# A change to a kernel

A Trainium2 kernel in raw Bass. Each change is traced through the code before it is run; then its result is given, and at the end why.

## The inputs

From the reference program:

~~~python
kernel_name = 'mk_adaln_ffn_d2_seqx_r8_3db213'
~~~

The reference program's inputs, by name, type and shape:

~~~text
x: float32 [128, 32, 256]
itok_B_0_7: int32 [128]
fside_8xS_0: float32 [8, 32]
itok_B_0_6: int32 [128]
L0_cond_weights: float32 [8, 32, 32]
L0_ffn_gate_w: float32 [8, 256]
L0_ffn_w1: float32 [8, 176, 256]
L0_ffn_w2: float32 [8, 256, 176]
L0_ffn_w3: float32 [8, 176, 256]
L0_ffn_sw1: float32 [352, 256]
L0_ffn_sw2: float32 [256, 352]
L0_ffn_sw3: float32 [352, 256]
L1_cond_W: float32 [256, 256]
L1_cond_A: float32 [8, 16, 256]
L1_cond_Bm: float32 [8, 256, 16]
L1_cond_scalings: float32 [8]
L1_ffn_w_gating: float32 [2, 256, 1024]
L1_ffn_w_linear: float32 [1024, 256]
~~~

## The kernel

This version passes the check below. Parts that the changes do not touch are left out, as marked.

~~~python
from contextlib import ExitStack
import numpy as np
import concourse.bass as bass
from concourse import mybir
F32 = mybir.dt.float32
F32R = mybir.dt.float32r
BF16 = mybir.dt.bfloat16
F16 = mybir.dt.float16
F8 = mybir.dt.float8e4
I32 = mybir.dt.int32
ALU = mybir.AluOpType
ACT = mybir.ActivationFunctionType
AX = mybir.AxisListType
P = 128
BATCH, CH, D = 128, 32, 256
TOK = BATCH * CH
TILES = TOK // P
GT = 4
GTOK = GT * P
GROUPS = TILES // GT
BPT = P // CH
E, INNER = 8, 176
SHARED = 2 * INNER
REST = INNER - P
LO_AT = 64
COLS = 32
HALF = GROUPS // 2
SC = 118
SCH = [(0, SC), (SC, SC), (2 * SC, SHARED - 2 * SC)]
KC = D // P
HID = 1024
HC = HID // P
SLOT_TILES = 2 * TILES + E
PAIRS = SLOT_TILES // 2
USED_TILES = 2 * TILES + E - 1
WORDS = SLOT_TILES // 8
W_STEPS = PAIRS // 2 - 2
WG_COLS = KC * 2 * HID // W_STEPS
WL_COLS = HC * D // W_STEPS
L1_PARTS = 4
WARM = 22
EARLY = GROUPS - 2
ENTRIES = 2 * TILES
# ... lines 44 to 50 stand in the diff
C_TOKEN = C_PACK + SLOT_TILES
C_COLS = C_TOKEN + TILES
MIDDLE = TOK // 2
FP8_MAX = 240.0
LAST = ((0, 2, 6), (2, 3, 4), (3, 4, 5))
def tiles_of(i):
    return min(2, USED_TILES - 2 * i)
def adaln_ffn(nc, front_in, pick_in, adapters, consts, table, x, gate, sw13, sw2, rw13, rw2, l1w, scal, wgate, wlin, out, kept, slots_out):
    x_t = x.rearrange("(g j p) f -> g p j f", j=GT, p=P)
    out_t = out.rearrange("(g j p) f -> g p j f", j=GT, p=P)
    kept_t = kept.rearrange("(g j p) f -> g p j f", j=GT, p=P)
    slots_out_t = slots_out.rearrange("(t p) f -> p t f", p=P)
    ctx = ExitStack()
    with ctx:
        base = [(nc.sbuf_base + 63) // 64 * 64]
        def at(name, shape, dt, place=None):
            place = base if place is None else place
            size = int(np.prod(shape[1:])) * mybir.dt.size(dt)
            t = nc.alloc_sbuf_tensor_at(name, shape, dt, offset=place[0])
            place[0] += (size + 63) // 64 * 64
            return t
        def sem(name):
# ... lines 73 to 100 left out
        assert early[0] <= base[0], (early[0], base[0])
# ... lines 102 to 106 left out
        after_routed = base[0]
        w13raw = at("w13raw", [P, E, KC * SHARED], F32, [after_routed - 8 * 2 * D * E - 4 * KC * SHARED * E])
        w2raw = at("w2raw", [P, E, 2 * D], F32, [after_routed - 4 * 2 * D * E])
        xt_at = base[0]
        xtT = at("xtT", [P, GROUPS - 1, KC, GTOK], F32)
        pf = [xt_at]
        places = at("places", [P, ENTRIES, SLOT_TILES], F16, pf)
        lanes_rest = at("lanes_rest", [P, ENTRIES - FIRST_LANES, P], F16, pf)
        assert pf[0] <= xt_at + 16 * KC * GTOK, pf
        xtL = at("xtL", [P, GROUPS - 2, KC, GTOK], F32R, [xt_at])
        rings_at = base[0]
        hidden_at = rings_at + 4 * GT * D
        top_at = (nc.sbuf_usable_end - 8 * (KC * 2 * SHARED + 3 * D)) // 64 * 64
        top = [top_at]
        sw13h = at("sw13h", [P, KC, 2 * SHARED], F32R, top)
        sw13l = at("sw13l", [P, KC, 2 * SHARED], F32R, top)
        sw2h = at("sw2h", [SC, 3, D], F32R, top)
        sw2l = at("sw2l", [SC, 3, D], F32R, top)
        pr = [xt_at]
        l1st = at("l1st", [P, 4, D], F32, pr)
        wgst = at("wgst", [P, 2, WG_COLS], F32, pr)
        wlst = at("wlst", [P, 2, WL_COLS], F32, pr)
# ... lines 129 to 142 stand in the diff
        after_rings = pr[0]
        pc = [after_rings]
        l1h = at("l1h", [P, 4, D], F32R, pc)
        l1l = at("l1l", [P, 4, D], F32R, pc)
        wg8 = at("wg8", [P, KC, 2, HID], F8, pc)
        wl8 = at("wl8", [P, HC, D], F8, pc)
        px = [pc[0]]
        xtL_last = at("xtL_last", [P, KC, GTOK], F32R, [px[0]])
        xtT_last = at("xtT_last", [P, KC, GTOK], F32, px)
        xsh = at("xsh", [P, 2, KC, GTOK], F32R, px)
        assert px[0] <= top_at, (px[0], top_at)
        xtr = at("xtr", [P, GROUPS - 1, GT, D], F32, [rings_at])
        routing_at = rings_at + 4 * (GROUPS - 1) * GT * D
        def xtr_of(g):
            return xtr[:, g] if g < GROUPS - 1 else xtr_last[:, :, :]
        def xT_of(g):
            return xtT[:, g] if g < GROUPS - 1 else xtT_last[:, :, :]
        def x_hi_of(i):
            return xsh[:, i % 2 if i <= EARLY else 0]
        def x_lo_of(i):
            return xtL[:, i] if i < EARLY else xsh[:, 1] if i == EARLY else xtL_last[:, :, :]
        def hidden(name, place):
            return (at("sil" + name, [SC, 2, GTOK], F32, place), at("hsf" + name, [SC, 2, GTOK], F32, place),
                    at("hsh" + name, [SC, 3, GTOK], F32R, place), at("hsl" + name, [SC, 3, GTOK], F32R, place))
        ps_ = [hidden_at]
        hidden_s = hidden("", ps_)
        assert ps_[0] <= routing_at, (ps_[0], routing_at)
        pl = [rings_at]
        hidden_late = hidden("_late", pl)
        assert pl[0] <= rings_at + 40 * GTOK, (pl[0], rings_at)
# ... lines 173 to 201 left out
        assert pq[0] <= pc[0], (pq[0], pc[0])
# ... lines 203 to 210 left out
        xmh = at("xmh", [P, KC, GTOK], F32R, q)
        xml = at("xml", [P, KC, GTOK], F32R, q)
        xaf = at("xaf", [P, GTOK], F32, q)
        xah = at("xah", [P, GTOK], F32R, q)
        xal = at("xal", [P, GTOK], F32R, q)
        h8 = at("h8", [P, 2, KC, GTOK], F8, q)
        gel = at("gel", [P, 2, GTOK], BF16, q)
        ff1 = at("ff1", [P, 2, GTOK], BF16, q)
        actb = at("actb", [P, 4, GTOK], BF16, q)
        act8 = at("act8", [P, HC, GTOK], F8, q)
        ob = at("ob", [P, GT, D], BF16, q)
        fin = at("fin", [P, 2, GT, D], F32, q)
        assert q[0] <= after_routed
        bank = [psum(f"bank{i}", [P, 512]) for i in range(8)]
        S = {}
        def s(name):
            if name not in S:
                S[name] = sem(name)
            return S[name]
        for name in ("ids_in front_in pick_in table_in const_in shapes_in gate_in sw_in hot_ready rows_ready c_link c_prep out_ready bias_made bias_ready "
# ... lines 231 to 234 left out
                     "xr_T xr_hi xr_split up_done silr_ready hr_ready hr_T hr_hi hr_split y_done y_kept "
# ... lines 236 to 243 left out
        xg_in = [sem(f"xg_in{k}") for k in range(GATHERS)]
# ... lines 245 to 249 left out
        ident = cst[:, C_ID:C_ID + P]
        def picks(t0, t1):
            shape = [P, t1 - t0, CH, E]
            return (tabr[:, :, :].unsqueeze(1).broadcast_to(shape),
                    hot[:, t0:t1, :].unsqueeze(2).broadcast_to(shape))
        block = ctx.enter_context(nc.Block())
        @block.sync
        def _(sp):
# ... lines 258 to 296 left out
            for i in range(PAIRS):
                if i % 2 == 0 and i // 2 < W_STEPS:
                    load_step(i // 2)
                sp.wait_ge(s("y_kept"), i + 1)
                n = tiles_of(i)
                sp.dma_start(slots_out_t[:, 2 * i:2 * i + n, :], yr[:, i % 2].rearrange("p (j f) -> p j f", j=2)[:, 0:n]).then_inc(y_out[i % 2], 16)
            for k in range(2):
                sp.wait_ge(y_out[k], 16 * PAIRS // 2)
# ... lines 305 to 314 left out
        def _(pool):
# ... lines 316 to 321 left out
            pool.tensor_scalar(hot_out[:, :], pick[:, 0:BATCH], pick[:, BATCH + CH:BATCH + CH + 1].bitcast(F32),
                              pick[:, BATCH + CH + 1:].bitcast(F32), ALU.is_equal, ALU.mult).then_inc(s("out_ready"), 1)
# ... lines 324 to 338 left out
            for c in range(POOL_PLACES):
# ... lines 340 to 342 left out
                pool.tensor_scalar(places[:, c, :], cst[:, C_J:C_J + SLOT_TILES], placef[:, c:c + 1],
                                   cst[:, C_TOKEN + t:C_TOKEN + t + 1], ALU.is_equal, ALU.mult).then_inc(s("r_places"), 1)
# ... lines 345 to 348 left out
            for i in range(PAIRS):
                if i >= GATHERS:
                    pool.wait_ge(s("xr_T"), i - GATHERS + 1)
                for j in range(tiles_of(i)):
                    pool.indirect_dma_start(out=xg[i % GATHERS][:, j, :], out_offset=None, in_=kept,
                                            in_offset=bass.IndirectOffsetOnAxis(perm[:, 2 * i + j:2 * i + j + 1], 0)
                                            ).then_inc(xg_in[i % GATHERS], 16)
# ... lines 356 to 395 left out
        def _(act):
# ... lines 397 to 407 left out
            def shared_x_hi(i):
# ... lines 409 to 412 left out
                act.activation(x_hi_of(i).rearrange("p a b -> p (a b)"), xT_of(i)[:, :, :].rearrange("p a b -> p (a b)"),
                               ACT.Copy).then_inc(s("xs_hi"), 1)
            def keep_xT(i):
                for c in range(KC):
                    act.wait_ge(s("T_done"), i * KC + c + 1)
                    act.activation(xT_of(i)[:, c, :], bank[6 + c][:, :], ACT.Copy).then_inc(s("xtT_ready"), 1)
            def keep_raw(h):
                act.wait_ge(s("raw_done"), h + 1)
                act.activation(lraw[:, h, :], bank[4 + h][:, 0:P], ACT.Copy).then_inc(s("raw_kept"), 1)
            act.wait_ge(s("bias_made"), 1)
            act.activation(bias[:, :], bank[5][:, 0:TILES], ACT.Copy).then_inc(s("bias_ready"), 1)
# ... lines 424 to 435 left out
            def shared_h_hi(i, c, buffers=hidden_s, first=False):
# ... lines 437 to 441 left out
                act.activation(hsh[0:rows, c, :], hsf[0:rows, b, :], ACT.Copy).then_inc(s("hh_ready"), 1)
# ... lines 443 to 450 left out
            def routed_weight_hi(i):
                act.wait_ge(rw_in[i], 32)
                act.activation(w13h[:, i, :], w13raw[:, i, :], ACT.Copy)
                act.activation(w2h[:, i, :], w2raw[:, i, :], ACT.Copy).then_inc(s("rw_hi"), 1)
# ... lines 455 to 478 left out
            def token_places(c0, c1):
                for c in range(c0, c1):
                    t = c % TILES
                    act.wait_ge(s("r_equal"), c - POOL_PLACES + 1)
                    act.activation(places[:, c, :], places[:, c, :], ACT.Copy, scale=cst[:, C_TOKEN + t:C_TOKEN + t + 1]
                                   ).then_inc(s("r_scaled"), 1)
            shared_act(1)
            shared_x_hi(3)
            routed_weight_hi(3)
            routed_weight_hi(4)
            shared_act(2)
            shared_x_hi(4)
            for e in range(5, E):
                routed_weight_hi(e)
            shared_act(3)
            shared_x_hi(5)
            token_places(28, 36)
            shared_act(4, between=((36, 44), (44, 54), (54, ENTRIES)))
            shared_x_hi(6)
            shared_act(5)
            def routed_x_hi(i, k):
                act.wait_ge(s("xr_T"), i + 1)
                n = tiles_of(i) * KC * P
                act.activation(xgh[:, k, 0:n], bank[3 - k][:, 0:n], ACT.Copy).then_inc(s("xr_hi"), 1)
            def routed_silu(i):
                for j in range(tiles_of(i)):
# ... lines 505 to 515 stand in the diff
                if not first:
                    act.wait_ge(y_out[k], i * 8 - 8 * k)
                n = tiles_of(i) * D
                act.activation(yr[:, k, 0:n], bank[5 + k][:, 0:n], ACT.Copy).then_inc(s("y_kept"), 1)
# ... lines 520 to 541 stand in the diff
            shared_act(EARLY + 1, hidden_late)
            def x_hi(g, first=False):
                act.wait_ge(s("xm_T"), g + 1)
                if not first:
                    act.wait_ge(s("H_done"), g * 2)
                for c in range(KC):
                    act.activation(xmh[:, c, :], bank[4 + c][:, :], ACT.Copy).then_inc(s("xm_hi"), 1)
            def xa_hi(g):
                act.wait_ge(s("xa_m"), g + 1)
                act.activation(xah[:, :], xaf[:, :], ACT.Copy).then_inc(s("xa_hi"), 1)
            def gelu(g, c, first=False):
                b = c % 2
                act.wait_ge(s("gate_done"), g * HC + c + 1)
                if not first or c >= 2:
                    act.wait_ge(s("act_ready"), g * HC + c - 1)
                act.activation(gel[:, b, :], bank[b][:, :], ACT.Gelu_apprx_tanh).then_inc(s("gel_ready"), 1)
                act.wait_ge(s("up2_done"), g * HC + c + 1)
                act.activation(ff1[:, b, :], bank[2 + b][:, :], ACT.Copy).then_inc(s("ff1_ready"), 1)
            def down_out(g, h, first=False):
                act.wait_ge(s("down_done"), g * 2 + h + 1)
                if not first:
                    act.wait_ge(s("fin_ready"), g * 2 - 1 + h)
                act.activation(ob[:, 2 * h:2 * h + 2, :].rearrange("p a b -> p (a b)"), bank[6 + h][:, :],
                               ACT.Copy).then_inc(s("ob_ready"), 1)
            def last_out():
                g = GROUPS - 1
                down_out(g - 1, 1)
                for n, (j0, j1, b) in enumerate(LAST):
                    act.wait_ge(s("fin_ready"), g * 2 - 1 if n == 0 else g * 2)
                    act.wait_ge(s("down_done"), g * 2 + n + 1)
                    act.activation(ob[:, j0:j1, :].rearrange("p a b -> p (a b)"),
                                   bank[b][:, 0:(j1 - j0) * D], ACT.Copy).then_inc(s("ob_ready"), 1)
# ... lines 574 to 592 left out
        def _(dve):
            links = [0]
            def link(ins):
                links[0] += 1
                ins.then_inc(s("c_link"), 1)
                dve.wait_ge(s("c_link"), links[0])
            dve.wait_ge(s("front_in"), 16)
            def one_hot_rows(t0, t1):
                shape = [P, t1 - t0, E]
                dve.tensor_tensor(hot[:, t0:t1, :], front[:, t0:t1].unsqueeze(2).broadcast_to(shape),
                                  front[:, TILES:].bitcast(F32).unsqueeze(1).broadcast_to(shape), ALU.is_equal
# ... lines 604 to 606 left out
            def weigh_rows(t0, t1):
                link(dve.tensor_tensor(prod[:, 0:t1 - t0], *picks(t0, t1), ALU.mult))
# ... lines 609 to 614 left out
            def shared_x_lo(i):
# ... lines 616 to 620 left out
                dve.tensor_tensor(x_lo_of(i).rearrange("p a b -> p (a b)"), xT_of(i)[:, :, :].rearrange("p a b -> p (a b)"),
                                  x_hi_of(i).bitcast(F32).rearrange("p a b -> p (a b)"), ALU.subtract).then_inc(s("xs_split"), 1)
# ... lines 623 to 628 left out
            def shared_weight_lo(k):
                dve.wait_ge(s("sw_hi"), k + 1)
                if k < KC:
                    dve.tensor_tensor(sw13l[:, k, :], swst[:, k * 2 * SHARED:(k + 1) * 2 * SHARED],
                                      sw13h[:, k, :].bitcast(F32), ALU.subtract).then_inc(s("sw_split"), 1)
                else:
                    dve.tensor_tensor(sw2l[:, :, :].rearrange("p a b -> p (a b)"), sw2st[0:SC, :],
                                      sw2h[:, :, :].bitcast(F32).rearrange("p a b -> p (a b)"), ALU.subtract
# ... lines 637 to 650 left out
            dve.tensor_scalar(amask[:, :], idi[:, :], cst[:, C_ADAPTER:C_ADAPTER + 1], scl[:, 0:1],
                              ALU.is_equal, ALU.mult)
# ... lines 653 to 656 left out
            def hidden_mul(i, c, buffers=hidden_s):
# ... lines 658 to 663 left out
                dve.tensor_tensor(hsf[0:rows, b, :], sil[0:rows, b, :], bank[2 + b][0:rows, :],
                                  ALU.mult).then_inc(s("h_ready"), 1)
            def hidden_lo(i, c, buffers=hidden_s):
# ... lines 667 to 669 left out
                dve.tensor_tensor(hsl[0:rows, c, :], hsf[0:rows, b, :], hsh[0:rows, c, :].bitcast(F32),
                                  ALU.subtract).then_inc(s("hs_split"), 1)
# ... lines 672 to 676 left out
            def routed_weight_lo(i):
                dve.wait_ge(s("rw_hi"), i + 1)
                for raw, hi, lo in ((w13raw, w13h, w13l), (w2raw, w2h, w2l)):
                    ins = dve.tensor_tensor(lo[:, i, :], raw[:, i, :], hi[:, i, :].bitcast(F32), ALU.subtract)
                ins.then_inc(s("rw_split"), 1)
            def over_e(v):
                return v.unsqueeze(2).broadcast_to([P, TILES, E])
            desc = cst[:, C_DESC:C_DESC + E].unsqueeze(1).broadcast_to([P, TILES, E])
# ... lines 685 to 688 left out
            def shifted(h):
                dve.wait_ge(s("logit_psum"), h + 1)
                link(dve.tensor_reduce(half(s1, h).rearrange("p (m j) -> p m j", m=HALF), logit(h), AX.X, ALU.max))
                return dve.tensor_tensor(half(r1, h).rearrange("p (m j) e -> p m j e", m=HALF), logit(h),
                                         half(s1, h).rearrange("p (m j) -> p m j", m=HALF).unsqueeze(3).broadcast_to([P, HALF, GT, E]),
                                         ALU.subtract)
# ... lines 695 to 703 left out
            def nearest(hot):
                link(dve.tensor_reduce(s1[:, :], r3[:, :, :], AX.X, ALU.max))
                link(dve.tensor_tensor(hot, r3[:, :, :], over_e(s1[:, :]), ALU.is_equal))
            dve.wait_ge(s("m_sub"), 1)
            link(dve.scalar_tensor_tensor(r3[:, :, :], r1[:, :, :], 0.0, desc, ALU.is_equal, ALU.mult))
            nearest(oh1[:, :, :])
            hidden_mul(0, 1)
            link(dve.scalar_tensor_tensor(r3[:, :, :], oh1[:, :, :], MASKED, r1[:, :, :], ALU.mult, ALU.add))
# ... lines 712 to 715 left out
            link(dve.tensor_tensor(r3[:, :, :], r3[:, :, :], desc, ALU.mult))
            hidden_lo(0, 2)
            nearest(oh2[:, :, :])
            link(dve.tensor_tensor(ohb[:, :, :], oh1[:, :, :].rearrange("p t e -> p e t"), oh2[:, :, :].rearrange("p t e -> p e t"),
                                   ALU.add))
            dve.wait_ge(s("c_prep"), 3)
            dve.tensor_tensor_scan(upto[:, :, :].rearrange("p e t -> p (e t)"), segm[:, :, :].rearrange("p e t -> p (e t)"),
                                   ohb[:, :, :].rearrange("p e t -> p (e t)"), 0.0, ALU.mult, ALU.add).then_inc(s("r_ob"), 1)
# ... lines 724 to 726 left out
            link(dve.tensor_scalar(n1[:, :], bank[4][:, TILES * E:TILES * E + E], float(P - 1), None, ALU.add))
            link(dve.tensor_scalar(n2[:, :], n1[:, :], 7, None, ALU.arith_shift_right))
            link(dve.tensor_copy(nt[:, :], n2[:, :]))
            link(dve.tensor_tensor(nn[:, :, :], nt[:, :].unsqueeze(1).broadcast_to([P, E, E]),
                                   cst[:, C_EXCL:C_EXCL + E * E].rearrange("p (a b) -> p a b", a=E), ALU.mult))
            link(dve.tensor_reduce(start[:, :], nn[:, :, :], AX.X, ALU.add))
# ... lines 733 to 735 left out
            link(dve.scalar_tensor_tensor(r3[:, :, :], start[:, :].unsqueeze(1).broadcast_to([P, TILES, E]), float(P),
                                          bank[4][:, 0:TILES * E].rearrange("p (e t) -> p t e", t=TILES), ALU.mult, ALU.add))
            link(dve.tensor_tensor(r1[:, :, :], r3[:, :, :], oh1[:, :, :], ALU.mult))
            hidden_mul(1, 1)
            link(dve.tensor_tensor(r3[:, :, :], r3[:, :, :], oh2[:, :, :], ALU.mult))
            dve.tensor_reduce(s3[:, 0, :], r1[:, :, :], AX.X, ALU.add)
            hidden_lo(1, 1)
            link(dve.tensor_reduce(s3[:, 1, :], r3[:, :, :], AX.X, ALU.add))
            link(dve.tensor_copy(slot[:, :, :], s3[:, :, :]))
            flat = slot[:, :, :].rearrange("p k t -> p (k t)")
            link(dve.tensor_scalar(placei[:, :], flat, 7, None, ALU.arith_shift_right))
            dve.tensor_copy(placef[:, :], placei[:, :]).then_inc(s("r_digits"), 1)
            hidden_mul(1, 2)
            link(dve.tensor_scalar(lanei[:, :], flat, P - 1, None, ALU.bitwise_and))
# ... lines 750 to 753 left out
            def one_hot_lanes(c0, c1):
                dst = lanes_first[:, c0:c1, :] if c1 <= FIRST_LANES else lanes_rest[:, c0 - FIRST_LANES:c1 - FIRST_LANES, :]
                dve.tensor_tensor(dst, seq[:, :].unsqueeze(1).broadcast_to([P, c1 - c0, P]),
                                  lanef[:, c0:c1].unsqueeze(2).broadcast_to([P, c1 - c0, P]), ALU.is_equal
                                  ).then_inc(s("r_lanes"), c1 - c0)
            def one_hot_places(c0, c1):
                dve.tensor_tensor(places[:, c0:c1, :], seq[:, 0:SLOT_TILES].unsqueeze(1).broadcast_to([P, c1 - c0, SLOT_TILES]),
                                  placeh[:, c0:c1].unsqueeze(2).broadcast_to([P, c1 - c0, SLOT_TILES]), ALU.is_equal
                                  ).then_inc(s("r_equal"), c1 - c0)
            def probability(k, hot):
                link(dve.tensor_tensor(r1[:, :, :], r3[:, :, :], hot, ALU.mult))
                link(dve.tensor_reduce(prob[:, k, :], r1[:, :, :], AX.X, ALU.max))
# ... lines 766 to 769 left out
            link(dve.tensor_reduce(s2[:, :], r2[:, :, :], AX.X, ALU.add))
            link(dve.reciprocal(s1[:, :], s2[:, :]))
            link(dve.tensor_tensor(r3[:, :, :], r2[:, :, :], over_e(s1[:, :]), ALU.mult))
# ... lines 773 to 777 left out
            link(dve.tensor_tensor(te1[:, :, :], cst[0:1, C_J:C_J + SLOT_TILES].unsqueeze(2).broadcast_to([1, SLOT_TILES, E]),
                                   end[0:1, :].unsqueeze(1).broadcast_to([1, SLOT_TILES, E]), ALU.is_ge))
            link(dve.tensor_reduce(te2[:, :], te1[:, :, :], AX.X, ALU.add))
            hidden_lo(2, 2)
            link(dve.tensor_scalar(te3[:, :], te2[:, :], float(E - 1), None, ALU.min))
            link(dve.tensor_tensor(te2[:, :], te3[:, :], cst[0:1, C_PACK:C_PACK + SLOT_TILES], ALU.mult))
            link(dve.tensor_reduce(words[:, :], te2[:, :].rearrange("p (q m) -> p q m", m=8), AX.X, ALU.add))
# ... lines 785 to 814 left out
            one_hot_lanes(FIRST_LANES + 18, ENTRIES)
            hidden_lo(4, 2)
            routed_weight_lo(3)
            hidden_mul(5, 0)
            add_shared(4, [0])
            hidden_lo(5, 0)
            dve.wait_ge(s("r_listed"), 1)
            dve.tensor_scalar(perm[:, :], bank[5][:, 0:SLOT_TILES], float(MIDDLE), None, ALU.add).then_inc(s("r_perm"), 1)
            add_shared(4, [1])
            routed_weight_lo(4)
            hidden_mul(5, 1)
            routed_weight_lo(5)
            hidden_lo(5, 1)
            hidden_mul(5, 2)
            routed_weight_lo(6)
            hidden_lo(5, 2)
            routed_weight_lo(7)
            def routed_x_lo(i, k):
                dve.wait_ge(s("xr_hi"), i + 1)
                n = tiles_of(i) * KC * P
                dve.tensor_tensor(xgl[:, k, 0:n], bank[3 - k][:, 0:n], xgh[:, k, 0:n].bitcast(F32),
                                  ALU.subtract).then_inc(s("xr_split"), 1)
# ... lines 837 to 860 stand in the diff
                dve.wait_ge(st_in[p % 2], 32 * (p // 2 + 1))
                at_g, at_l = p * WG_COLS, p * WL_COLS
                dve.tensor_scalar(wg8[:, :, :, :].rearrange("p a b c -> p (a b c)")[:, at_g:at_g + WG_COLS],
                                  wgst[:, p % 2, :], FP8_MAX, -FP8_MAX, ALU.min, ALU.max, saturate=False)
                dve.tensor_scalar(wl8[:, :, :].rearrange("p a b -> p (a b)")[:, at_l:at_l + WL_COLS],
                                  wlst[:, p % 2, :], FP8_MAX, -FP8_MAX, ALU.min, ALU.max, saturate=False
                                  ).then_inc(s("w_cast"), 1)
            def second_lo(q):
# ... lines 869 to 884 stand in the diff
            add_shared(EARLY)
            def combine_a(g, k, j):
                dve.scalar_tensor_tensor(ga[:, k, j, :], ga[:, k, j, :], prob[:, 0, bass.ds(g * GT + j, 1)],
                                         xres[:, bass.ds(g * GT + j, 1), :].rearrange("p a b -> p (a b)"),
                                         ALU.mult, ALU.add).then_inc(s("comb_a"), 1)
            def combine_b(g, k, j):
                dve.wait_ge(s("comb_a"), g * GT + j + 1)
                dve.scalar_tensor_tensor(xm[:, k, j, :], gb[:, k, j, :], prob[:, 1, bass.ds(g * GT + j, 1)],
                                         ga[:, k, j, :], ALU.mult, ALU.add).then_inc(s("comb_done"), 1)
            def gathered(g, k):
                dve.wait_ge(yg_in[k], g * 64 + 64 * k)
            def x_lo(g):
                for c in range(KC):
                    dve.wait_ge(s("xm_hi"), g * KC + c + 1)
                    dve.tensor_tensor(xml[:, c, :], bank[4 + c][:, :], xmh[:, c, :].bitcast(F32),
                                      ALU.subtract).then_inc(s("xm_split"), 1)
            def xa_mask(g):
                nb = GT * BPT
                dve.wait_ge(s("xa_done"), g + 1)
                dve.tensor_tensor(xaf[:, :].rearrange("p (b c) -> p b c", b=nb), bank[4][:, :].rearrange("p (b c) -> p b c", b=nb),
                                  amask[:, bass.ds(g * nb, nb)].unsqueeze(2).broadcast_to([P, nb, CH]),
                                  ALU.mult).then_inc(s("xa_m"), 1)
            def xa_lo(g):
                dve.wait_ge(s("xa_hi"), g + 1)
                dve.tensor_tensor(xal[:, :], xaf[:, :], xah[:, :].bitcast(F32), ALU.subtract).then_inc(s("xa_split"), 1)
# ... lines 910 to 914 left out
            def gated(g, c, first):
# ... lines 916 to 923 left out
                dve.tensor_tensor(actb[:, c % 4, :], gel[:, b, :], ff1[:, b, :], ALU.mult).then_inc(s("act_ready"), 1)
# ... lines 925 to 990 left out
        def _(pe):
            def three(dst, ah, al, bh, bl, first, last):
                pe.matmul(dst, al, bh, start=first, stop=False, skip_group_check=True)
                pe.matmul(dst, ah, bl, start=False, stop=False, skip_group_check=True)
                return pe.matmul(dst, ah, bh, start=False, stop=last, skip_group_check=True)
# ... lines 996 to 1006 left out
            def transpose_xt(i):
                if i >= 1:
                    pe.wait_ge(s("xtT_ready"), i * 2)
                for b in range(BPT):
                    pe.wait_ge(s("xt_ready"), i * BPT + b + 1)
                    for c in range(KC):
                        ins = pe.transpose(bank[6 + c][:, :].rearrange("p (j b r) -> p b j r", j=GT, b=BPT)[:, b],
                                           xtr_of(i)[:, b, c * P:(c + 1) * P], ident)
                        if b == BPT - 1:
                            ins.then_inc(s("T_done"), 1)
            def router(i):
                h, m = i // HALF, i % HALF
                pe.wait_ge(s("xtT_ready"), i * 2 + 2)
                for c in range(KC):
                    for j in range(GT):
                        ins = pe.matmul(bank[4 + h][j * COLS:(j + 1) * COLS, 0:P], gate4[:, c, m, :],
                                        xT_of(i)[:, c, j * P:(j + 1) * P], start=(m == 0 and c == 0),
                                        stop=(m == HALF - 1 and c == KC - 1), tile_position=(0, j * COLS), skip_group_check=True)
                if m == HALF - 1:
                    ins.then_inc(s("raw_done"), 1)
            def logits(h):
                pe.wait_ge(s("raw_kept"), h + 1)
                pe.transpose(bank[4 + h][:, P:2 * P], lraw[:, h, :], ident).then_inc(s("logit_psum"), 1)
# ... lines 1030 to 1051 left out
            def ranks():
                pe.wait_ge(s("r_ob"), 1)
                pe.matmul(bank[4][:, 0:TILES * E], lowb[:, :], ohb[:, :, :].rearrange("p e t -> p (e t)"),
                          start=True, stop=False, skip_group_check=True)
                pe.wait_ge(s("c_prep"), 3)
                pe.matmul(bank[4][:, 0:TILES * E], onesb[:, :], upto[:, :, :].rearrange("p e t -> p (e t)"),
                          start=False, stop=False, skip_group_check=True)
                pe.matmul(bank[4][:, TILES * E:TILES * E + E], onesb[:, :], upto[:, :, TILES - 1:TILES].rearrange("p e t -> p (e t)"),
                          start=False, stop=True, skip_group_check=True).then_inc(s("r_rank"), 1)
            def listed(c0, c1):
                for c in range(c0, c1):
# ... lines 1063 to 1068 left out
                    ins = pe.matmul(bank[5][:, 0:SLOT_TILES], lane, places[:, c, :],
                                    start=(c == 0), stop=(c == ENTRIES - 1), skip_group_check=True)
                if c1 == ENTRIES:
                    ins.then_inc(s("r_listed"), 1)
            def shared_up(i, first=False, parts=range(6)):
                if parts[0] == 0:
                    pe.wait_ge(s("xs_split"), i + 1)
                for part in parts:
# ... lines 1077 to 1081 left out
                    for k in range(KC):
                        ins = three(bank[2 * factor + c % 2][0:rows, :], sw13h[:, k, col:col + rows],
                                    sw13l[:, k, col:col + rows], x_hi_of(i)[:, k, :], x_lo_of(i)[:, k, :], k == 0, k == KC - 1)
                    ins.then_inc(s("u_done" if factor else "g_done"), 1)
            def shared_down(i, buffers=hidden_s, first=False, chunks=range(3)):
# ... lines 1087 to 1089 left out
                for c in chunks:
                    rows = SCH[c][1]
                    pe.wait_ge(s("hs_split"), i * 3 + c + 1)
                    for j in range(GT):
                        ins = three(bank[6 + j // 2][:, (j % 2) * D:(j % 2 + 1) * D],
# ... lines 1095 to 1124 left out
            shared_up(EARLY - 1, parts=[1])
            listed(24, 44)
            shared_down(EARLY - 2, chunks=[2])
            listed(44, ENTRIES)
            shared_up(EARLY - 1, parts=range(2, 6))
            def routed_T(i, k, first=False):
                pe.wait_ge(xg_in[i % GATHERS], i // GATHERS * 32 + 16 * tiles_of(i))
                if not first:
                    pe.wait_ge(s("xr_split"), i - 1)
                for j in range(tiles_of(i)):
                    for c in range(KC):
                        col = (j * KC + c) * P
                        ins = pe.transpose(bank[3 - k][:, col:col + P], xg[i % GATHERS][:, j, c * P:(c + 1) * P], ident)
                ins.then_inc(s("xr_T"), 1)
            def routed_up(i, k, experts, first=False):
                pe.wait_ge(s("xr_split"), i + 1)
                if not first:
                    pe.wait_ge(s("hr_ready"), 2 * i)
                for j in range(tiles_of(i)):
                    for c in range(KC):
                        x_at = slice((j * KC + c) * P, (j * KC + c + 1) * P)
                        wh, wl = (w[:, bass.ds(experts[j], 1), c * SHARED:(c + 1) * SHARED].rearrange("p a f -> p (a f)")
# ... lines 1147 to 1159 stand in the diff
                if not first:
                    pe.wait_ge(s("y_kept"), i - 1)
                elif i == 1:
# ... lines 1163 to 1176 stand in the diff
                one = [(word // E ** m) % E for m in range(8)]
                return [one[m:m + 2] for m in range(0, 8, 2)]
            pe.wait_ge(s("r_expert"), 1)
            experts = experts_of(0)
            shared_down(EARLY - 1, chunks=range(2))
            routed_T(0, 0, True)
            shared_down(EARLY - 1, chunks=[2])
# ... lines 1184 to 1199 stand in the diff
                    pe.wait_ge(s("comb_done"), (g + 1) * GT)
                    pe.wait_ge(s("h8_ready"), g * KC)
                for j in tiles:
                    if first:
                        pe.wait_ge(s("comb_done"), j + 1)
                    for c in range(KC):
                        ins = pe.transpose(bank[4 + c][:, j * P:(j + 1) * P], xm[:, k, j, c * P:(c + 1) * P], ident)
                if tiles[-1] == GT - 1:
                    ins.then_inc(s("xm_T"), 1)
            def adapters_down(g):
                pe.wait_ge(s("xm_split"), (g + 1) * KC)
                for c in range(KC):
                    ins = three(bank[4][:, :], l1h[:, 2, c * P:(c + 1) * P], l1l[:, 2, c * P:(c + 1) * P],
                                xmh[:, c, :], xml[:, c, :], c == 0, c == KC - 1)
                ins.then_inc(s("xa_done"), 1)
            def linear(g, o):
                if o == 1:
                    pe.wait_ge(s("xa_m"), g + 1)
                o_at = slice(o * P, (o + 1) * P)
                for c in range(KC):
                    three(bank[5 - o][:, :], l1h[:, c, o_at], l1l[:, c, o_at], xmh[:, c, :], xml[:, c, :], c == 0, False)
            def adapters_up(g):
                pe.wait_ge(s("xa_split"), g + 1)
                for o in range(KC):
                    o_at = slice(o * P, (o + 1) * P)
                    three(bank[5 - o][:, :], l1h[:, 3, o_at], l1l[:, 3, o_at], xah[:, :], xal[:, :], False, True
# ... lines 1226 to 1237 left out
            def ffn_down(g, half, first, chunks=range(HC)):
# ... lines 1239 to 1244 left out
                for c in chunks:
                    for j in range(2 * half, 2 * half + 2):
                        ins = pe.matmul(bank[6 + half][:, (j % 2) * D:(j % 2 + 1) * D], act8[:, c, j * P:(j + 1) * P],
                                        wl8[:, c, :], start=(c == 0 and j % 2 == 0), stop=(c == HC - 1),
                                        skip_group_check=True)
# ... lines 1250 to 1254 left out
            pe.wait_ge(s("y_kept"), PAIRS)
# ... lines 1256 to 1259 left out
            pe.wait_ge(s("l1_ready"), L1_PARTS)
            pe.wait_ge(s("w_cast"), W_STEPS)
# ... lines 1262 to 1266 left out
            def last_down():
                g = GROUPS - 1
                pe.wait_ge(s("ob_ready"), g * 2 - 1)
                def product(c, j, b, at):
                    return pe.matmul(bank[b][:, at * D:(at + 1) * D], act8[:, c, j * P:(j + 1) * P], wl8[:, c, :],
                                     start=(c == 0 and at == 0), stop=(c == HC - 1), skip_group_check=True)
# ... lines 1273 to 1325 left out
def kernel(x, itok_B_0_7, fside_8xS_0, itok_B_0_6, L0_cond_weights, L0_ffn_gate_w, L0_ffn_w1, L0_ffn_w2, L0_ffn_w3,
# ... lines 1327 to 1336 left out
    for at in (0, LO_AT):
        rw2[at:at + REST, :, 1] = L0_ffn_w2.transpose(2, 0, 1)[P:]
# ... lines 1339 to 1343 left out
    ins = {
        "front": np.concatenate([np.repeat(itok_B_0_7, CH).reshape(TILES, P).T,
                                 shapes.view(np.int32)], 1),
        "pick": np.concatenate([np.tile(subjects.transpose(1, 0, 2).reshape(1, BATCH), (E, 1)),
                                np.concatenate([fside_8xS_0.reshape(E, CH), np.arange(E, dtype=f)[:, None], np.ones((E, 1), f)],
                                               1).view(np.int32)], 1),
# ... lines 1350 to 1375 left out
~~~

## The check

Each version is built for the chip and then run in the instruction-level simulator with its race detector on. The run must end, and the outputs must be finite and agree with the reference within bounds. A version can fail by a data race, a semaphore race, a deadlock, NaN or inf, wrong values, a read of memory that it has not written, or a refusal by the build. The simulator fills memory that was never written with NaN and refuses most reads of bytes that still belong to an earlier tile.

## Change 1, to the kernel above

~~~diff
--- before.py
+++ after.py
@@ -44,7 +44,7 @@
 FIRST_LANES = 36
 POOL_PLACES = 28
 SPREAD = 2
-GATHERS = 3
+GATHERS = 4
 MASKED = -1e30
 C_ID, C_LOW, C_BLK, _, C_ADAPTER, _, C_DESC, C_EXCL, C_J = 0, 128, 256, 260, 261, 262, 264, 272, 336
 C_PACK = C_J + P
@@ -129,14 +129,14 @@
         px = [xt_at + 16 * KC * GTOK - 4096]
         assert pr[0] <= px[0], (pr[0], px[0])
         xg = [at(f"xg{k}", [P, 2, D], F32, px) for k in range(GATHERS)]
-        assert px[0] <= xt_at + 18 * KC * GTOK, px
+        assert px[0] <= xt_at + 20 * KC * GTOK, px
         pr = [rings_at]
         xgh = at("xgh", [P, 2, 2 * KC * P], F32R, pr)
         xgl = at("xgl", [P, 2, 2 * KC * P], F32R, pr)
         silr = at("silr", [P, 2, INNER], F32, pr)
-        hr = at("hr", [P, 3, P], F32, pr)
-        hrh = at("hrh", [P, 2, 2, P], F32R, pr)
-        hrl = at("hrl", [P, 2, P], F32R, pr)
+        hr = at("hr", [P, 2, 3, P], F32, pr)
+        hrh = at("hrh", [P, 2, 2, 2, P], F32R, pr)
+        hrl = at("hrl", [P, 2, 2, P], F32R, pr)
         assert pr[0] <= rings_at + 40 * GTOK, (pr[0], rings_at)
         pr = [rings_at + 40 * GTOK]
         yr = at("yr", [P, 2, 2 * D], F32, pr)
@@ -505,11 +505,11 @@
                     act.wait_ge(s("up_done"), 2 * i + j + 1)
                     act.activation(silr[:, j, :], bank[j][:, 0:INNER], ACT.Silu).then_inc(s("silr_ready"), 1)
             def routed_h_hi(i):
-                act.wait_ge(s("hr_T"), i + 1)
-                n = tiles_of(i)
-                act.activation(hrh[:, 0:n, 0, :], bank[4][:, 0:n * P].rearrange("p (a b) -> p a b", a=n), ACT.Copy
-                               ).then_inc(s("hr_hi"), 1)
-                act.activation(hrh[:, 0:n, 1, :], bank[7][:, 0:P].unsqueeze(1).broadcast_to([P, n, P]), ACT.Copy
+                act.wait_ge(s("hr_T"), i + 1 if i < 2 else i // 2 * 2 + 2)
+                n, k = tiles_of(i), i % 2
+                act.activation(hrh[:, k, 0:n, 0, :], bank[4][:, k * 2 * P:(k * 2 + n) * P].rearrange("p (a b) -> p a b", a=n),
+                               ACT.Copy).then_inc(s("hr_hi"), 1)
+                act.activation(hrh[:, k, 0:n, 1, :], bank[7][:, k * P:(k + 1) * P].unsqueeze(1).broadcast_to([P, n, P]), ACT.Copy
                                ).then_inc(s("hr_hi"), 1)
             def routed_y(i, k, first=False):
                 act.wait_ge(s("y_done"), i + 1)
@@ -520,22 +520,37 @@
             routed_x_hi(0, 0)
             routed_x_hi(1, 1)
             routed_silu(0)
-            def routed(i, k, first=False):
-                routed_h_hi(i - 1)
-                routed_x_hi(i + 1, k)
-                routed_silu(i)
-                routed_y(i - 1, k, first)
             def second_hi(q):
                 act.wait_ge(s("l1_in"), 16)
                 act.activation(l1h[:, q, :], l1st[:, q, :], ACT.Copy).then_inc(s("l1_hi"), 1)
-            for i in range(1, PAIRS - 1):
-                routed(i, (i + 1) % 2, i <= 2)
-                if 4 <= i < 4 + L1_PARTS:
-                    second_hi(i - 4)
+            routed_h_hi(0)
+            routed_x_hi(2, 0)
+            routed_silu(1)
+            routed_y(0, 0, True)
+            routed_h_hi(1)
+            routed_x_hi(3, 1)
+            routed_silu(2)
+            routed_x_hi(4, 0)
+            routed_silu(3)
+            routed_x_hi(5, 1)
+            routed_y(1, 1, True)
+            for n in range(4, PAIRS, 2):
+                routed_h_hi(n - 2)
+                routed_h_hi(n - 1)
+                routed_silu(n)
+                if n + 2 < PAIRS:
+                    routed_x_hi(n + 2, 0)
+                routed_y(n - 2, 0)
+                routed_silu(n + 1)
+                if n + 2 < PAIRS:
+                    routed_x_hi(n + 3, 1)
+                routed_y(n - 1, 1)
+                if n < 4 + L1_PARTS:
+                    second_hi(n - 4)
+                    second_hi(n - 3)
             routed_h_hi(PAIRS - 2)
-            routed_silu(PAIRS - 1)
+            routed_h_hi(PAIRS - 1)
             routed_y(PAIRS - 2, 0)
-            routed_h_hi(PAIRS - 1)
             routed_y(PAIRS - 1, 1)
             shared_act(EARLY, hidden_late)
             shared_x_hi(EARLY + 1)
@@ -837,24 +852,26 @@
             def routed_mul(i):
                 for j in range(tiles_of(i)):
                     dve.wait_ge(s("silr_ready"), 2 * i + j + 1)
-                    dve.tensor_tensor(hr[:, j, :], silr[:, j, 0:P], bank[j][:, INNER:INNER + P], ALU.mult)
-                    dve.tensor_tensor(hr[:, 2, j * LO_AT:j * LO_AT + REST], silr[:, j, P:INNER], bank[j][:, INNER + P:2 * INNER],
-                                      ALU.mult).then_inc(s("hr_ready"), 1)
+                    dve.tensor_tensor(hr[:, i % 2, j, :], silr[:, j, 0:P], bank[j][:, INNER:INNER + P], ALU.mult)
+                    dve.tensor_tensor(hr[:, i % 2, 2, j * LO_AT:j * LO_AT + REST], silr[:, j, P:INNER],
+                                      bank[j][:, INNER + P:2 * INNER], ALU.mult).then_inc(s("hr_ready"), 1)
             def routed_h_lo(i):
                 dve.wait_ge(s("hr_hi"), 2 * i + 1)
-                n = tiles_of(i)
-                dve.tensor_tensor(hrl[:, 0:n, :], bank[4][:, 0:n * P].rearrange("p (a b) -> p a b", a=n),
-                                  hrh[:, 0:n, 0, :].bitcast(F32), ALU.subtract).then_inc(s("hr_split"), 1)
+                n, k = tiles_of(i), i % 2
+                dve.tensor_tensor(hrl[:, k, 0:n, :], bank[4][:, k * 2 * P:(k * 2 + n) * P].rearrange("p (a b) -> p a b", a=n),
+                                  hrh[:, k, 0:n, 0, :].bitcast(F32), ALU.subtract).then_inc(s("hr_split"), 1)
                 dve.wait_ge(s("hr_hi"), 2 * i + 2)
                 spare = slice(LO_AT, LO_AT + REST)
                 for j, own, other in ((0, slice(0, REST), spare), (1, spare, slice(0, REST)))[0:n]:
-                    ins = dve.tensor_tensor(hrh[other, j, 1, :], bank[7][own, 0:P], hrh[own, j, 1, :].bitcast(F32), ALU.subtract)
+                    ins = dve.tensor_tensor(hrh[other, k, j, 1, :], bank[7][own, k * P:(k + 1) * P],
+                                            hrh[own, k, j, 1, :].bitcast(F32), ALU.subtract)
                 ins.then_inc(s("hr_split"), 1)
             dve.wait_ge(s("hs_split"), EARLY * 3)
             routed_x_lo(0, 0)
             add_shared(EARLY - 1)
             routed_x_lo(1, 1)
-            link(dve.tensor_scalar(hr[:, 2, :], ident[:, 0:P], 0.0, None, ALU.mult))
+            for k in range(2):
+                link(dve.tensor_scalar(hr[:, k, 2, :], ident[:, 0:P], 0.0, None, ALU.mult))
             routed_mul(0)
             shared_x_lo(EARLY)
             def cast_step(p):
@@ -869,16 +886,30 @@
                 dve.wait_ge(s("l1_hi"), q + 1)
                 dve.tensor_tensor(l1l[:, q, :], l1st[:, q, :], l1h[:, q, :].bitcast(F32), ALU.subtract
                                   ).then_inc(s("l1_ready"), 1)
-            for i in range(1, PAIRS - 1):
-                routed_h_lo(i - 1)
-                routed_x_lo(i + 1, (i + 1) % 2)
-                routed_mul(i)
-                if i % 2 == 0 and 2 <= i < 2 + 2 * W_STEPS:
-                    cast_step((i - 2) // 2)
-                if i % 2 == 1 and 5 <= i < 5 + 2 * L1_PARTS:
-                    second_lo((i - 5) // 2)
+            routed_h_lo(0)
+            routed_x_lo(2, 0)
+            routed_mul(1)
+            routed_h_lo(1)
+            routed_x_lo(3, 1)
+            routed_mul(2)
+            routed_x_lo(4, 0)
+            routed_mul(3)
+            routed_x_lo(5, 1)
+            cast_step(0)
+            for n in range(4, PAIRS, 2):
+                routed_h_lo(n - 2)
+                routed_h_lo(n - 1)
+                routed_mul(n)
+                if n + 2 < PAIRS:
+                    routed_x_lo(n + 2, 0)
+                routed_mul(n + 1)
+                if n + 2 < PAIRS:
+                    routed_x_lo(n + 3, 1)
+                if n < 2 + 2 * W_STEPS:
+                    cast_step((n - 2) // 2)
+                if n < 4 + 2 * L1_PARTS:
+                    second_lo((n - 4) // 2)
             routed_h_lo(PAIRS - 2)
-            routed_mul(PAIRS - 1)
             routed_h_lo(PAIRS - 1)
             shared_mul(EARLY, buffers=hidden_late)
             shared_x_lo(EARLY + 1)
@@ -1147,13 +1178,14 @@
                                   for w in (w13h, w13l))
                         ins = three(bank[j][:, 0:SHARED], xgh[:, k, x_at], xgl[:, k, x_at], wh, wl, c == 0, c == KC - 1)
                     ins.then_inc(s("up_done"), 1)
-            def routed_hT(i, first=False):
+            def routed_hT(i):
                 pe.wait_ge(s("hr_ready"), 2 * i + tiles_of(i))
-                if not first:
+                if i == 1 or (i >= 2 and i % 2 == 0):
                     pe.wait_ge(s("hr_split"), 2 * i)
+                k = i % 2
                 for j in range(tiles_of(i)):
-                    pe.transpose(bank[4][:, j * P:(j + 1) * P], hr[:, j, :], ident)
-                ins = pe.transpose(bank[7][:, 0:P], hr[:, 2, :], ident)
+                    pe.transpose(bank[4][:, (k * 2 + j) * P:(k * 2 + j + 1) * P], hr[:, k, j, :], ident)
+                ins = pe.transpose(bank[7][:, k * P:(k + 1) * P], hr[:, k, 2, :], ident)
                 ins.then_inc(s("hr_T"), 1)
             def routed_down(i, k, experts, first=False):
                 pe.wait_ge(s("hr_split"), 2 * i + 1)
@@ -1163,14 +1195,14 @@
                     pe.wait_ge(s("z_added"), 2 * EARLY)
                 for j in range(tiles_of(i)):
                     wh, wl = (w[:, bass.ds(experts[j], 1), 0:D].rearrange("p a f -> p (a f)") for w in (w2h, w2l))
-                    three(bank[5 + k][:, j * D:(j + 1) * D], hrh[:, j, 0, :], hrl[:, j, :], wh, wl, j == 0, False)
+                    three(bank[5 + k][:, j * D:(j + 1) * D], hrh[:, k, j, 0, :], hrl[:, k, j, :], wh, wl, j == 0, False)
                 pe.wait_ge(s("hr_split"), 2 * i + 2)
                 for j in range(tiles_of(i)):
                     dst = bank[5 + k][:, j * D:(j + 1) * D]
                     both = w2h[0:LO_AT + REST, bass.ds(experts[j], 1), D:2 * D].rearrange("p a f -> p (a f)")
                     rest = w2l[0:LO_AT + REST, bass.ds(experts[j], 1), D:2 * D].rearrange("p a f -> p (a f)")
-                    pe.matmul(dst, hrh[0:LO_AT + REST, j, 1, :], rest, start=False, stop=False, skip_group_check=True)
-                    ins = pe.matmul(dst, hrh[0:LO_AT + REST, j, 1, :], both, start=False, stop=True, skip_group_check=True)
+                    pe.matmul(dst, hrh[0:LO_AT + REST, k, j, 1, :], rest, start=False, stop=False, skip_group_check=True)
+                    ins = pe.matmul(dst, hrh[0:LO_AT + REST, k, j, 1, :], both, start=False, stop=True, skip_group_check=True)
                 ins.then_inc(s("y_done"), 1)
             def experts_of(q):
                 word = pe.value_load(tword[0:1, q:q + 1], min_val=0, max_val=E ** 8 - 1)
@@ -1184,16 +1216,33 @@
             routed_T(1, 1, True)
             pe.wait_ge(s("rw_split"), E)
             routed_up(0, 0, experts[0], True)
-            for n in range(1, PAIRS):
-                if n + 1 < PAIRS:
-                    routed_T(n + 1, (n + 1) % 2)
-                routed_hT(n - 1, n == 1)
-                routed_up(n, n % 2, experts[n])
-                if n % 4 == 3 and n + 1 < PAIRS:
-                    experts += experts_of((n + 1) // 4)
-                routed_down(n - 1, (n - 1) % 2, experts[n - 1], n <= 2)
+            routed_T(2, 0)
+            routed_hT(0)
+            routed_up(1, 1, experts[1])
+            routed_down(0, 0, experts[0], True)
+            routed_T(3, 1)
+            routed_hT(1)
+            routed_up(2, 0, experts[2])
+            routed_T(4, 0)
+            routed_T(5, 1)
+            routed_up(3, 1, experts[3])
+            experts += experts_of(1)
+            routed_down(1, 1, experts[1], True)
+            for n in range(4, PAIRS, 2):
+                routed_hT(n - 2)
+                routed_hT(n - 1)
+                for i in range(n + 2, min(n + 4, PAIRS)):
+                    routed_T(i, i % 2)
+                routed_up(n, 0, experts[n])
+                routed_down(n - 2, 0, experts[n - 2])
+                routed_up(n + 1, 1, experts[n + 1])
+                if n % 4 == 2 and n + 2 < PAIRS:
+                    experts += experts_of((n + 2) // 4)
+                routed_down(n - 1, 1, experts[n - 1])
+            routed_hT(PAIRS - 2)
             routed_hT(PAIRS - 1)
             shared_up(EARLY, parts=[0])
+            routed_down(PAIRS - 2, 0, experts[PAIRS - 2])
             routed_down(PAIRS - 1, 1, experts[PAIRS - 1])
             def mid_T(g, k, first=False, tiles=range(GT)):
                 if not first:
~~~

### Trace

1. The hunks in order.
- `GATHERS` 3→4: a fourth `xg` buffer, an `xg_in` semaphore, and the modulus of gathers and `routed_T`.
- Layout: the `xg` bound becomes 20·KC·GTOK; `hr`, `hrh` and `hrl` get a parity dimension.
- ACT `routed_h_hi`: parity halves of banks 4 and 7, and a paired `hr_T` wait.
- ACT loop: unrolled start, then two pairs per trip, with `second_hi` twice.
- DVE `routed_mul` and `routed_h_lo` take parity indices; two zeroing links; loop paired with `cast_step` and `second_lo`.
- PE `routed_hT` and `routed_down` take parity; `hr_split` wait only for i==1 and even i; loop and tail reordered.

2. Constants: TILES 32, SLOT_TILES 72, PAIRS 36, USED_TILES 71, W_STEPS 16, EARLY 6. Pair 35 has one tile.

3. `xg` space. It starts at xt_at+12288; each buffer takes 2048 bytes, so four end at 20480 = 20·1024. The assert holds exactly. Is the new 18432..20480 still in use? It is the second half of `xtT`/`xtL` group 4 (16384..20480), whose first half `xg2` already took. Gathers need `perm`, which DVE writes after `r_listed` and `add_shared(4, [0])`. PE issues `listed(44, ENTRIES)` after `shared_down(EARLY - 2, chunks=[2])`, hence after the group-4 up products. Group 5 begins at 20480 and is untouched. The pool waits before the loop are left out, but the printed producer chain closes it.

4. Ring space from rings_at: xgh 4096, xgl 4096, silr 1408, hr 3072, hrh 4096, hrl 2048, total 18816, under 20480. `hr` spans 9600..12672, `hrh` to 16768, `hrl` to 18816, so they now cover more of `hsh` and 384 bytes of `hsl`. Could shared_down(5) still read those? The first write, the zeroing link, follows `add_shared(EARLY - 1)`, which consumes the finished shared_down(5) result. ACT writes `hrh` only after `hr_T`, later on PE than those matmuls. At the end, `shared_act(EARLY, hidden_late)` follows y(35), so every routed read is over.

5. Gather counts. Pair i waits `i // 4 * 32 + 16 * tiles_of(i)`: pair 3 waits 32, pair 4 waits 64, pair 35 waits 8·32+16 = 272. Slot 3 receives 8 full pairs and one single, 272. Overwriting slot i%4 waits `xr_T` i-3, so the transpose of pair i-4 has completed. Counts agree.

6. `xgh`/`xgl`. x_hi(4,0) follows silu(2); x_hi(5,1) follows silu(3); in the loop x_hi(n+2) follows silu(n) and x_hi(n+3) follows silu(n+1). Each silu waits for that parity's up products. x_lo follows x_hi. Banks 3 and 2: T(i) waits `xr_split` i-1, hence x_lo(i-2).

7. `hr`. mul(2) reuses parity 0 after h_lo(0); mul(3) reuses parity 1 after h_lo(1); mul(n) and mul(n+1) follow h_lo(n-2) and h_lo(n-1). Both spare strips are zeroed from finite `ident`, so the transpose reads no unwritten columns. Pair 35 keeps pair 33's second half, finite and not used as its own tile.

8. `hrh`/`hrl`. h_hi(2) follows y(0), h_hi(3) follows y(1); in trip n, h_hi(n-2) and h_hi(n-1) follow y(n-4) and y(n-3) of the previous trip. h_hi(34) and h_hi(35) follow y(32) and y(33). The down reads have therefore completed.

9. PE writes against reads of banks 4 and 7. hT(1) waits `hr_split` 2. Even hT(n-2) waits 2(n-2), so every previous reader is done. Odd hT(n-1) has no such wait, yet h_hi for i≥2 waits `hr_T` ≥ i//2·2+2, so n=4 waits for 4 before any read. DVE follows `hr_hi`. No PE write meets a reader.

10. Reads against reads. After h_hi(n-2), ACT goes straight to h_hi(n-1) and reads bank 4 columns 256..511, while DVE's h_lo(n-2) may still read columns 0..255. No wait orders this pair, and bank 7 is similar. The Trainium skill's PSUM page says that two engines reading one bank and quadrant together collide on silicon. In the data sense neither access writes, the columns are disjoint, and no value depends on their order. Whether the simulator's detector counts read against read is not settled by these lines. This stays open as a risk.

11. Banks 0 and 1: up(n) waits `hr_ready` 2n; the final shared_up part follows hT(35), which waits 71, exactly the total from 35 full pairs and one single. Banks 5 and 6: down(i) waits `y_kept` i-1, so y(i-2) is copied; down(1) retains its `z_added` wait.

12. Start order on PE: T2, hT0, up1, down0, T3, hT1, up2, T4, T5, up3, down1. T5 needs `xr_split` 4; x_lo(3) needs only T3 and h_hi(1), both obtainable after hT1. up3 needs `hr_ready` 6, from mul(2) after silu(2). ACT x_hi(4) has T4 before up3. down1 gets `hr_split` 4 from h_lo(1). No cycle.

13. Trip n=20: PE hT18 and hT19 need mul(19), done in trip 18; T22 and T23 need x_lo(20) and x_lo(21), also trip 18. down18 needs y(16), up21 needs mul(20), down19 needs y(17). ACT and DVE emit these without waiting for later PE work. Last trip n=34 issues no T; the tail needs `y_kept` 33 and 34, already reached.

14. Auxiliary steps: casts are 0, then n=4..32 giving 1..15, sixteen in all. `second_hi` covers 0..3 at n=4 and 6; `second_lo` covers 0..3 at n=4..10. Cast p in trip 2p+2 needs the load after y(2p-1), from the previous ACT trip. `load_step`'s own waits are left out. Expert words: word 1 before the loop, words 2..8 at n=6..30; up(8) finds experts 8 loaded.

15. Forecast: data hazards, counts and deadlock chains close. The riskiest new writing access is the unguarded odd hT beside its partner in bank 4, closed by the rounded `hr_T` wait. The remaining doubt is the unordered ACT/DVE read pair of step 10, a possible bank conflict but no data hazard. A pass is the likelier result.

Verdict before the run: it passes the check (chance of passing: 69 in 100).

### Result

The version failed with a data race.

~~~text
PsumBankConflict: PSUM bank conflict (core 0): DVE READ(bank4) and the earlier Activation READ(bank4) both use PSUM bank 4, partitions 0-31, and nothing orders them: the earlier instruction is Activation instruction #173 and engine DVE is only synchronized with Activation instructions through #171.
Prior Instruction I-1294 : ACT Activation wait:S[hr_T]>=4 out=[dt.float32r@hrh_98_set+512:[[1024, 128], [256, 2], [1, 128]]] in=[dt.float32@bank4_set+256:[[512, 128], [1, 256]], 0, 1, 0] func=ActivationFunctionType.Copy  update:S[hr_hi]++1
Current Instruction I-2517 : DVE TensorTensor wait:S[hr_hi]>=5 out=[dt.float32r@hrl_99_set:[[512, 128], [1, 256]]] in=[dt.float32@bank4_set:[[512, 128], [1, 256]], dt.float32@hrh_98_set:[[1024, 128], [256, 2], [1, 128]]] op=AluOpType.subtract  update:S[hr_split]++1
~~~

## Trying a fix

Step 10 found it. In trip `n=4`, Activation #173 is the `bank[4]` read of `routed_h_hi(3)`; DVE's `hr_hi` wait of 5 in `routed_h_lo(2)` reaches only #171. Waiting for all four increments there orders both `bank[4]` and `bank[7]`.

~~~diff
--- before.py
+++ after.py
@@ -857,5 +857,5 @@
                                       bank[j][:, INNER + P:2 * INNER], ALU.mult).then_inc(s("hr_ready"), 1)
             def routed_h_lo(i):
-                dve.wait_ge(s("hr_hi"), 2 * i + 1)
+                dve.wait_ge(s("hr_hi"), 2 * i + 1 if i < 2 or i % 2 == 1 else 2 * i + 4)
                 n, k = tiles_of(i), i % 2
                 dve.tensor_tensor(hrl[:, k, 0:n, :], bank[4][:, k * 2 * P:(k * 2 + n) * P].rearrange("p (a b) -> p a b", a=n),
~~~

Each even call from pair 2 now waits for both pairs' ACT reads; pair 34 waits for 72, exactly the total. The next ACT reads follow PE's `hr_split` wait. Neither `routed_h_hi` call needs DVE work from that `routed_h_lo`, so no cycle arises. Pairs 0 and 1 keep their alternating order. The remaining risk is a later conflict hidden by this stop, perhaps at a left-out line; a pass is likely. Chance of passing: 88 in 100.

The patched version passed the check.

The pass confirms that the raised wait removes the conflict and that the check finds no later one behind it. The patched version was not run on a chip. It cures the fault and keeps the whole change. It gives up DVE overlap: for `bank[4]` alone `2 * i + 3` would do, and only the `bank[7]` read needs `2 * i + 4`. Another place is ACT's odd `routed_h_hi`, which could wait for the even pair's `hr_split`.

## Why change 1 failed

The deciding rule is on the PSUM page of the Trainium skill: two engines may not access one bank and quadrant at once, reads included, whatever the columns.

Before the change, `routed_hT(i)` waited for `hr_split` at `2 * i` for every pair but the first. ACT's next `hr_T` count could therefore come only after DVE had finished with the previous pair. After the change, the odd `routed_hT` from pair 3 on has no such wait, and both `routed_h_hi` calls of a trip need only the two `hr_T` counts. ACT's reads for the odd pair can then run beside DVE's `routed_h_lo` of the even pair.

The skill page measures read-against-read collisions as an error with mostly wrong data, so a chip is exposed when the two overlap. Change 1 was not run on one.

The trace in hindsight. Step 10 had the exact pair but discounted it as reads on disjoint columns and left the checker's view open. Its claim that no value depends on the order of the two reads is false for a chip, where colliding reads mostly return wrong data. The check reports it as a data race, and that decided the case. Step 15 carried the discount into a pass forecast.

Step 9 is true that PE writes meet no reader, but it tested only PE against the readers. The patched version keeps both parities in shared banks and orders those readers instead.

To carry over. When two pipeline stages are packed into halves of one PSUM bank, check every pair of engines on that bank and quadrant, reads against reads included, and require that a wait or a chain of waits orders them, even where the columns are disjoint.
